# A change to a kernel

A Trainium2 kernel in raw Bass. Each change is traced through the code before it is run; then its result is given, and at the end why.

## The inputs

From the reference program:

~~~python
kernel_name = 'mk_seq_postln_d2_jaxref_r8_17c5dd'
~~~

The reference program's inputs, by name, type and shape:

~~~text
L0_attn_x: float32 [4, 512, 128]
L0_attn_Wq: float32 [128, 128]
L0_attn_bq: float32 [128]
L0_attn_Wk: float32 [128, 32]
L0_attn_bk: float32 [32]
L0_attn_Wv: float32 [128, 32]
L0_attn_bv: float32 [32]
L0_attn_ln_g: float32 [128]
L0_attn_ln_b: float32 [128]
L0_attn_Wo: float32 [128, 128]
L0_attn_bo: float32 [128]
L0_ffn_gate_w: float32 [8, 128]
L0_ffn_w1: float32 [8, 128, 704]
L0_ffn_w2: float32 [8, 704, 128]
L0_ffn_w3: float32 [8, 128, 704]
L1_attn_Wq: float32 [128, 64]
L1_attn_Wk: float32 [128, 64]
L1_attn_Wv: float32 [128, 128]
L1_ffn_W1: float32 [128, 512]
L1_ffn_b1: float32 [512]
L1_ffn_quantum_phases: float32 [512]
L1_ffn_quantum_weights_real: float32 [512]
L1_ffn_quantum_weights_imag: float32 [512]
L1_ffn_W2: float32 [512, 128]
L1_ffn_b2: float32 [128]
~~~

## The kernel

This version passes the check below. Parts that the changes do not touch are left out, as marked.

~~~python
from contextlib import ExitStack
import numpy as np
import concourse.bass as bass
from concourse import mybir
FP32 = mybir.dt.float32
FP32R = mybir.dt.float32r
BF16 = mybir.dt.bfloat16
I32 = mybir.dt.int32
ALU = mybir.AluOpType
ACT = mybir.ActivationFunctionType
AX = mybir.AxisListType
P = 128
B, S, D = 4, 512, 128
NT = S // P
H, G, HD = 4, 4, 8
NH = H * G
KV = H * HD
PARTS = 3
TERMS = PARTS * PARTS
ROWS = 96
E, FF0 = 4, 704
FULL = FF0 // P
TAIL = FF0 - FULL * P
NM = E * FF0 // P
DQ = 64
FF1 = 512
NF = FF1 // P
EPS = 1e-5
NEG = -1e30
SCALE0 = float(HD) ** -0.5
# ... lines 31 to 37 left out
MAX_GROUPS = [(qt, h0, hn) for qt, hn in ((0, 4), (1, 2), (2, 1), (3, 1)) for h0 in range(0, NH, 2 * hn)]
TILE_GROUPS = [[j for j, (qt, _, _) in enumerate(MAX_GROUPS) if qt == t] for t in range(NT)]
UNITS = [(t, kb, pair) for t in range(NT) for kb in [t] + list(range(t)) for pair in range(H // 2)]
# ... lines 41 to 44 left out
LAST_STEP = [max(n for n, (t, _) in enumerate(STEPS) if t == q) for q in range(NT)]
FIRST_UNIT = [min(n for n, (t, _, _) in enumerate(UNITS) if t == q) for q in range(NT)]
# ... lines 47 to 52 left out
X_BATCHES, X_BANKS, X_COL = ((0, 1, 2), (3,)), (7, 4), (0, 2)
NX = len(X_BATCHES)
STACK_FIRST = [("k", 0), ("k", 1)] + [("q", n) for n in range(4)]
STACK_BANKS = (4, 6, 4, 5, 6, 7)
EARLY_UNITS = 7
DOWN_BANKS = (5, 6, 7, 4)
W1_BANKS = [(0, 2, 7, 4)[m % 4] for m in range(NM)]
W3_BANKS = [(1, 3)[m % 2] if m < 8 else (3, 6, 1)[m % 3] for m in range(NM)]
W1_BEFORE = [max([k for k in range(m) if W1_BANKS[k] == W1_BANKS[m]], default=None) for m in range(NM)]
W3_BEFORE = [max([k for k in range(m) if W3_BANKS[k] == W3_BANKS[m]], default=None) for m in range(NM)]
GROUPS1 = [(0, 2), (2, 1), (3, 1)]
NB1 = len(GROUPS1)
# ... lines 65 to 71 stand in the diff
PV_AT = (3, 5, 7, 11, 11, 13, 17, 17, 19)
O_AT = (5, 9, 15)
Z_AT = (12, 18)
OUT_TILES_AT = 15
FILL = (8, 2)
LAST = B - 1
HALVES = ((0, 1), (2, 3))
TAIL_BANKS = ((0, 1, 2, 3), (5, 6, 7, 4))
TAIL_HIDDEN = ((1, 3), (4, 5))
TAIL_Y = (0, 6)
TAIL_GROUP_BANKS = (0, 5, 6)
TAIL_SOONER = {22: 0, 25: 1, 26: 2, 29: 3}
N_TAIL = 46
DOWN_PIECES = NT * E * 2
DOWN_FIRST, DOWN_SKIP = 2, (0, 11, 21)
DOWN_EARLY, DOWN_LATE = 21, 24
LN_STAGES = 4
# ... lines 89 to 95 stand in the diff
def slot(n):
    return NU - 1 - n % NU
class Chain:
    def __init__(self, eng, sem, per):
        self.eng, self.sem, self.per = eng, sem, per
    def begin(self, b):
        self.base, self.n = b * self.per, 0
    def mark(self, ins):
        self.n += 1
        ins.then_inc(self.sem, 1)
    def wait(self):
        self.eng.wait_ge(self.sem, self.base + self.n)
# ... lines 108 to 112 left out
def build(nc, x, Wq0, bq0, Wk0, bk0, Wv0, bv0, ln_g, ln_b, Wo0, bo0, gate_w, w1, w2, w3,
          Wq1, Wk1, Wv1, fW1, fb1, theta, w_real, w_imag, fW2, fb2, out):
    ctx = ExitStack()
    with ctx:
        def sb(name, shape, dt=FP32):
            return ctx.enter_context(nc.sbuf_tensor(name, shape, dt))
        def sem(name):
            return ctx.enter_context(nc.semaphore(name))
        ident = sb("ident", [P, P])
        ident_h = sb("ident_h", [P, P], BF16)
        zero_h = sb("zero_h", [P, P], BF16)
        future_h = sb("future_h", [P, 4, P], BF16)
        past_h = sb("past_h", [P, 4, P], BF16)
        before = sb("before", [P, E, E])
        wq0 = sb("wq0", [P, D])
        wk0 = sb("wk0", [P, KV])
        wv0 = sb("wv0", [P, KV])
        wo0 = sb("wo0", [P, D])
        vec_rows = sb("vec_rows", [N_VEC, P])
# ... lines 132 to 138 stand in the diff
        up_hi = [sb(f"up{n}_hi", [P, NM, P], FP32R) for n in range(2)]
        up_lo = [sb(f"up{n}_lo", [P, NM, P], FP32R) for n in range(2)]
        down = sb("down", [P, E * (FULL + 1), D])
        wq1 = sb("wq1", [P, 2, DQ])
        wk1 = sb("wk1", [P, 2, DQ])
        wv1 = sb("wv1", [P, D])
        f1 = sb("f1", [P, FF1])
        f1_hi = sb("f1_hi", [P, FF1], FP32R)
        f1_lo = sb("f1_lo", [P, FF1], FP32R)
        f2 = sb("f2", [P, NF, D])
        th = sb("th", [P, 8, NF])
        xin = sb("xin", [P, NT, D])
        xres = sb("xres", [P, NT, D])
        zT = sb("zT", [P, S])
        qparts = sb("qparts", [P, PARTS, S], BF16)
        kparts = sb("kparts", [KV, PARTS, S], BF16)
        q_head = sb("q_head", [P, NH, P], BF16)
        q_rest = sb("q_rest", [P, NH, S - P], BF16)
        kstack = sb("kstack", [P, H, S], BF16)
        vext = sb("vext", [P, NT, H, 32])
        negmax = sb("negmax", [P, NT, NH])
        nrest = sb("nrest", [P, NT, NH])
        nparts = sb("nparts", [P, NT, PARTS, NH], BF16)
        mparts = sb("mparts", [PARTS * NH, S], BF16)
# ... lines 163 to 165 left out
        stage = flat[:, 0:2 * E * FF0].rearrange("p (w e n) -> p w e n", w=2, e=E)
        staged = [(stage[:, w, :, 0:FULL * P], stage[:, w, :, FULL * P:FF0]) for w in range(2)]
        n_q, n_k = PARTS * NH * TERMS * HD // 2, PARTS * H * TERMS * HD // 2
        sel = flat[:, 2 * E * FF0:2 * E * FF0 + n_q + n_k]
        sel_q = sel[:, 0:n_q].bitcast(BF16).rearrange("p (a h r) -> p a h r", a=PARTS, h=NH)
        sel_k = sel[0:KV, n_q:n_q + n_k].bitcast(BF16).rearrange("p (a h r) -> p a h r", a=PARTS, h=H)
        uT = sb("uT", [P, NT, S])
        rest = (uT[:, 0, :], uT[0:KV, 1, :])
        rden0 = sb("rden0", [P, NT, NH])
        att = sb("att", [P, NT, D])
        attn = sb("attn", [P, NT, D])
        res1 = att
        x1 = sb("x1", [P, NT, D])
# ... lines 179 to 181 left out
        lg = sb("lg", [P, NT, E])
        lgx = sb("lgx", [P, 4, NT, E])
        cmp4 = sb("cmp4", [P, 2, NT, E, E])
        lgs = sb("lgs", [P, NT])
        cw = sb("cw", [P, NT, E])
        silu = sb("silu", [P, 3, S])
        spare = sb("spare", [P, 3])
        res = sb("res", [P, NT, D])
        x2 = sb("x2", [P, NT, D])
# ... lines 191 to 203 left out
        x3 = sb("x3", [P, NT, D])
        actT = uT
        y = sb("y", [P, NT, D])
        xT = y[:].rearrange("p t d -> p (t d)")
        carry = sb("carry", [P, 1 + NQ])
        power = sb("power", [P, NT])
        stats = [sb(f"stats{n}", [P, NT, 6]) for n in range(2)]
        mv = [sb(f"mv{n}", [P, NT, 2]) for n in range(2)]
        ln_s = [sb(f"ln_s{n}", [P, 2, NT]) for n in range(2)]
        ps = ctx.enter_context(nc.psum_tensor("ps", [P, 8, 512], FP32))
        q_scr = [nc.dram_tensor(f"q_scr{n}", (PARTS, HD, NH, w), BF16, kind="Internal").ap()
                 for n, w in enumerate((P, S - P))]
# ... lines 216 to 221 stand in the diff
        q_late_in = sem("q_late_in")
        pe_stack = sem("pe_stack")
        act_stack = sem("act_stack")
        w_warm = sem("w_warm")
        w_in = sem("w_in")
        w_out = sem("w_out")
        w_f1 = sem("w_f1")
        w_up_in = [sem(f"w_up_in{w}") for w in range(2)]
        w_down_in = sem("w_down_in")
        w_pool = sem("w_pool")
        w_zero = sem("w_zero")
        w_cleared = sem("w_cleared")
        w_dve = sem("w_dve")
# ... lines 235 to 237 left out
        w_pe = sem("w_pe")
# ... lines 239 to 311 left out
        dve_act = sem("dve_act")
        dve_y = sem("dve_y")
        ch1 = sem("ch1")
        var_z, root_z = sem("var_z"), sem("root_z")
        var_x1, root_x1 = sem("var_x1"), sem("root_x1")
        var_x2, root_x2 = sem("var_x2"), sem("root_x2")
        var_x3, root_x3 = sem("var_x3"), sem("root_x3")
        var_y, root_y = sem("var_y"), sem("root_y")
        NG = len(MAX_GROUPS)
        block = ctx.enter_context(nc.Block())
        x_v = x.rearrange("b (t p) d -> b p t d", p=P)
# ... lines 323 to 330 stand in the diff
            return (TAIL_GROUP_BANKS if final(b) else (5, 6, 5))[n]
        Q_COLS = (slice(0, P), slice(P, S))
        q_stacks = (q_head, q_rest)
        def q_tile(t):
            return q_head[:] if t == 0 else q_rest[:, :, (t - 1) * P:t * P]
        def half_cols(h):
            return slice(h * 2 * P, (h + 1) * 2 * P)
        def half_angles(h):
            return silu[:, 0:2, :].rearrange("p a (c n) -> p (a c) n", c=2) if h == 0 else ang[:, :, 2 * P:4 * P]
        def first(b):
            return isinstance(b, int) and b == 0
# ... lines 342 to 349 left out
        def _(sp):
            def load(dst, src, done=w_in):
                sp.dma_start(dst, src).then_inc(done, 16)
# ... lines 353 to 356 left out
            def restack(b):
# ... lines 358 to 370 left out
                for scr, stack in zip(q_scr, q_stacks):
                    for c in range(PARTS):
                        sp.dma_start(stack[PARTS * HD * c:PARTS * HD * (c + 1)].rearrange("p h n -> p (h n)"),
                                     scr.rearrange("a d h n -> (a d) (h n)")).then_inc(qk_in, 16)
                for c in range(PARTS):
                    for a in range(PARTS):
                        r0 = HD * (PARTS * c + a)
                        sp.dma_start(kstack[r0:r0 + HD], k_scr[c]).then_inc(qk_in, 16)
            def restack_max(b):
                sp.wait_ge(act_mrow, 1 * b + NT)
                for n, stack in enumerate(q_stacks):
                    for a in range(PARTS):
                        sp.dma_start(stack[ROWS + a:ROWS + a + 1],
                                     mparts[NH * a:NH * (a + 1), Q_COLS[n]]).then_inc(m_in[n], 16)
            def restack_max_first(t):
                sp.wait_ge(act_mrow, t + 1)
                for a in range(PARTS):
                    sp.dma_start(q_tile(t)[ROWS + a:ROWS + a + 1],
                                 mparts[NH * a:NH * (a + 1), t * P:(t + 1) * P]).then_inc(m_first[t], 16)
            def store(b):
                sp.wait_ge(dve_y, 1 * b + 1)
# ... lines 392 to 415 stand in the diff
                else:
                    sp.wait_ge(dve_qk, 1)
                sp.dma_start(q_scr[1][a].rearrange("d h n -> h d n"), qparts[:, a, Q_COLS[1]]).then_inc(q_late_out, 16)
            sp.wait_ge(q_late_out, 16 * PARTS)
            sp.wait_ge(w_zero, 2)
            sp.wait_ge(w_cleared, 1)
# ... lines 422 to 427 stand in the diff
            load(f2[:], fW2.rearrange("(f p) d -> p f d", p=P))
            sp.wait_ge(w_pool, Z_DOWN)
            for e in range(E):
                n0 = e * (FULL + 1)
                sp.dma_start(down[:, n0:n0 + FULL, :],
                             w2[e, 0:FULL * P, :].rearrange("(j p) d -> p j d", p=P)).then_inc(w_down_in, 16)
                p0 = TAIL * (e % 2)
                sp.dma_start(down[p0:p0 + TAIL, n0 + FULL, :], w2[e, FULL * P:, :]).then_inc(w_down_in, 16)
            def element(b, more):
                if not first(b):
                    if more:
# ... lines 439 to 442 left out
            element(0, True)
            for b in range(1, B - 1):
                element(b, True)
                store(b - 1)
            element(B - 1, False)
            store(B - 2)
            for h, tiles in enumerate(HALVES):
                sp.wait_ge(dve_y, LAST + h + 1)
                sp.dma_start(out_v[LAST, :, span(tiles), :], y[:, span(tiles), :]).then_inc(y_out, 16)
            sp.wait_ge(y_out, 16 * (B + 1) + 1)
        @block.gpsimd
# ... lines 454 to 470 stand in the diff
                             pattern=[[0, 4], [1, P]], channel_multiplier=-1).then_inc(w_pool, 1)
# ... lines 472 to 479 stand in the diff
                if first(b):
                    pool.wait_ge(pe_proj, 1)
                else:
                    pool.wait_ge(dve_wo, NZ * b)
                gp.tensor_tensor(xres[:], xin[:], bo_r[:].unsqueeze(1).to_broadcast([P, NT, D]),
                                 ALU.add).then_inc(x_res, 1)
            def masks(b, units):
                for n in units:
                    pool.wait_ge(act_exp, NQ * b + n + 1)
                    gp.tensor_tensor(carry[:, n + 1:n + 2], carry[:, 0:1], carry[:, 0:1], ALU.add)
                    spot = probs[:, slot(n), :].rearrange("p (a q) -> p a q", q=P)
                    gp.affine_select(out=spot, in_=spot, compare_op=ALU.is_ge, fill=0.0, base=0,
                                     pattern=[[0, 2 * G], [1, P]], channel_multiplier=-1).then_inc(pool_mask, 1)
            def root(b, n, var_done, root_done, batches=(tuple(range(NT)),), k=0):
                tiles = span(batches[k])
                pool.wait_ge(var_done, len(batches) * b + k + 1)
                gp.tensor_tensor(ln_s[n][:, 1, tiles], ln_s[n][:, 0, tiles], power[:, tiles],
                                 ALU.pow).then_inc(root_done, 1)
            def residual_x3(b):
                pool.wait_ge(pe_x3, 1 * b + 1)
                gp.tensor_tensor(x3[:], x3[:], b2_r[:].unsqueeze(1).to_broadcast([P, NT, D]),
                                 ALU.add).then_inc(pool_x3, 1)
            pool.wait_ge(w_pool, Z_CONST)
            pool.wait_ge(y_out, 1)
            gp.memset(kstack[64:P].rearrange("p h n -> p (h n)").bitcast(FP32), 0.0)
            gp.memset(q_head[64:P].rearrange("p h n -> p (h n)").bitcast(FP32), 0.0)
            gp.memset(q_rest[64:P, NH // 2:NH].rearrange("p h n -> p (h n)").bitcast(FP32), 0.0).then_inc(w_zero, 1)
            pool.wait_ge(w_zero, 1)
            gp.memset(kstack[ROWS:ROWS + PARTS].rearrange("p h n -> p (h n)").bitcast(FP32),
# ... lines 509 to 511 left out
            for w in (1, 0):
# ... lines 513 to 517 left out
                gp.dma_start(stage[:, w], (w1, w3)[w][0:E].rearrange("e d n -> d e n")).then_inc(w_up_in[w], 16)
            for n, (w, part) in enumerate(((1, 0), (1, 1), (0, 0), (0, 1))):
# ... lines 520 to 523 left out
                for e in range(low.shape[1]):
                    last = gp.tensor_tensor(low[:, e], raw[:, e], high[:, e], ALU.subtract)
# ... lines 526 to 528 left out
            gp.tensor_tensor(f1_lo[:], f1[:], f1_hi[:].bitcast(FP32), ALU.subtract).then_inc(w_lo, 1)
# ... lines 530 to 551 left out
            pool.wait_ge(w_in, 16 * N_SMALL)
# ... lines 553 to 555 left out
            def tail_root(h, var_done, root_done):
                tiles = span(HALVES[h])
                pool.wait_ge(var_done, LAST + h + 1)
                gp.tensor_tensor(ln_s[1][:, 1, tiles], ln_s[1][:, 0, tiles], power[:, tiles],
                                 ALU.pow).then_inc(root_done, 1)
            def tail_residual(h):
                tiles = span(HALVES[h])
                pool.wait_ge(pe_x3, LAST + h + 1)
                gp.tensor_tensor(x3[:, tiles, :], x3[:, tiles, :], b2_r[:].unsqueeze(1).to_broadcast([P, 2, D]),
# ... lines 565 to 574 left out
        def _(act):
            sc = nc.scalar
            def xT_out(b):
                act.wait_ge(pe_proj, 4 * b + 1)
                if not (isinstance(b, int) and b < 3):
                    act.wait_ge(y_out, 16 * (b - 2) + 1)
                sc.activation(xT, ps[:, 0, :], ACT.Copy).then_inc(act_xT, 1)
            def load_table(func, n):
                sc.activation(spare[:, n:n + 1], ident[:, 0:1], func)
            def part(b, which, a):
                dst, src, bias = ((qparts, ps[:, 1, :], bq_c), (kparts, ps[0:KV, 2, :], bk_c[0:KV]))[which]
                if a == 0:
# ... lines 587 to 589 left out
                    sc.activation(dst[:, a, :], src, ACT.Identity, bias=bias).then_inc(act_part, 1)
                else:
                    act.wait_ge(dve_part, 3 * b + which + (1 if first(b) else 2))
                    sc.activation(dst[:, a, :], rest[which], ACT.Copy).then_inc(act_part, 1)
            def max_rows(b, t=None):
                if first(b):
                    act.wait_ge(pe_mrow, t + 1)
                    sc.activation(mparts[:, t * P:(t + 1) * P], ps[0:PARTS * NH, ROW_BANKS[t], 0:P],
                                  ACT.Copy).then_inc(act_mrow, 1)
                else:
                    act.wait_ge(pe_mrow, 1 * b + NT)
                    sc.activation(mparts[:], ps[0:PARTS * NH, 0, :], ACT.Copy).then_inc(act_mrow, 1)
            def exps(b, n):
# ... lines 603 to 610 left out
                sc.activation(probs[:, slot(n), :].rearrange("p (a n) -> p a n", a=2),
                              ps[:, pair:pair + 2, :], ACT.Exp, scale=SCALE0).then_inc(act_exp, 1)
            def zT_out(b, k):
                tiles = Z_BATCHES[k]
                act.wait_ge(pe_z, NZ * b + k + 1)
                sc.activation(zT[:, columns(tiles)], ps[:, Z_BANKS[k], columns(tiles, 0)], ACT.Identity, bias=lnb_c,
                              scale=lng_c).then_inc(act_zT, 1)
            def x1_hi_out(b, k):
# ... lines 619 to 622 left out
                sc.activation(x1_hi[:, columns(tiles)], ps[:, X_BANKS[k], columns(tiles, X_COL[k])],
                              ACT.Copy).then_inc(act_x1hi, 1)
            def x1T_out(b, k):
                tiles = X_BATCHES[k]
                act.wait_ge(dve_x1lo, NX * b + k + 1)
                sc.activation(x1T[:, columns(tiles)], ps[:, X_BANKS[k], columns(tiles, X_COL[k])],
                              ACT.Copy).then_inc(act_x1T, 1)
            def gate_tanh(b):
                act.wait_ge(dve_lg, 2 * b + 2)
                sc.activation(lgx[:, 3], lgx[:, 2], ACT.Tanh).then_inc(act_gate, 1)
            def silus(b, m):
# ... lines 634 to 636 left out
                sc.activation(silu[:, m % 3, :], ps[:, W1_BANKS[m], :], ACT.Silu).then_inc(act_silu, 1)
            def qk1_out(b):
                act.wait_ge(pe_x2, 4 * b + 2)
                sc.activation(q1[:], ps[:, 6, :], ACT.Copy).then_inc(act_qk1, 1)
                act.wait_ge(pe_x2, 4 * b + 3)
                sc.activation(k1a[:], ps[:, 5, :], ACT.Copy).then_inc(act_qk1, 1)
                sc.activation(k1b[64:P, :], ps[64:P, 5, :], ACT.Copy).then_inc(act_qk1, 1)
            def v1_out(b):
                act.wait_ge(pe_x2, 4 * b + 4)
                sc.activation(four[:, 1, :], ps[:, 6, :], ACT.Copy).then_inc(act_v1, 1)
            def exp1(b, n):
# ... lines 648 to 652 left out
                for t in range(t0, t0 + nt):
                    w = (t + 1) * P
                    last = sc.activation(prob1[n][:, col:col + w], ps[:, bank1(b, n), col:col + w], ACT.Exp,
# ... lines 656 to 659 left out
            def x3_out(b):
                act.wait_ge(pe_x3, 1 * b + 1)
                sc.activation(x3_hi[:], ps[:, 6, :], ACT.Copy).then_inc(act_x3, 1)
            def hidden1_out(b, f):
                act.wait_ge(pe_h1, NF * b + f + 1)
                sc.activation(actT[:, f, :], ps[:, 5 + f % 2, :], ACT.Identity, bias=fb1_c[:, f:f + 1])
                sc.activation(ang[:, f, :], ps[:, 5 + f % 2, :], ACT.Identity, bias=th[:, 0, f:f + 1],
                              scale=0.1 / TWO_PI).then_inc(act_h1, 1)
            def sines(b, f):
                act.wait_ge(dve_ang, NF * b + f + 1)
                sc.activation(ang[:, f, :], ang[:, f, :], ACT.Sin, scale=TURN).then_inc(act_sin, 1)
# ... lines 671 to 681 stand in the diff
            act.wait_ge(w_zero, 2)
            act.wait_ge(w_cleared, 1)
            highs = ((1, 0), (1, 1), (0, 0), (0, 1))
            for n, (which, part_of) in enumerate(STACK_FIRST):
                act.wait_ge(pe_stack, n + 1)
                if which == "k":
                    dst = kstack[0:TERMS * HD, 2 * part_of:2 * part_of + 2, :]
                    made = ps[0:TERMS * HD, STACK_BANKS[n]:STACK_BANKS[n] + 2, :]
                else:
                    dst = q_head[0:TERMS * HD, G * part_of:G * (part_of + 1), :]
                    made = ps[0:TERMS * HD, STACK_BANKS[n], :].rearrange("p (h n) -> p h n", n=P)
                sc.activation(dst, made, ACT.Copy).then_inc(act_stack, 1)
            for n, (w, piece) in enumerate(highs):
                if n == 1:
                    max_rows(0, 0)
                if n == 2:
                    act.wait_ge(w_dve, W_TURNS)
                    sc.activation(th[:, 4:6, :], th[:, 2:4, :], ACT.Sin, scale=TURN).then_inc(w_act, 1)
                    load_table(ACT.Exp, 1)
                act.wait_ge(w_up_in[w], 16)
                sc.activation(up_parts(up_hi[w])[piece], staged[w][piece], ACT.Copy).then_inc(w_hi, 1)
            act.wait_ge(w_f1, 16)
            sc.activation(f1_hi[:], f1[:], ACT.Copy).then_inc(w_hi, 1)
            def element(b, more, back):
# ... lines 706 to 729 left out
                if more:
                    xT_out(b + 1)
# ... lines 732 to 763 left out
            def tail_qk1_out(h):
                c, (_, q_bank, k_bank, _) = half_cols(h), TAIL_BANKS[h]
                act.wait_ge(pe_x2, 4 * LAST + 4 * h + 2)
                sc.activation(q1[:, c], ps[:, q_bank, 0:2 * P], ACT.Copy).then_inc(act_qk1, 1)
                act.wait_ge(pe_x2, 4 * LAST + 4 * h + 3)
                sc.activation(k1a[:, c], ps[:, k_bank, 0:2 * P], ACT.Copy).then_inc(act_qk1, 1)
                sc.activation(k1b[64:P, c], ps[64:P, k_bank, 0:2 * P], ACT.Copy).then_inc(act_qk1, 1)
            def tail_v1_out(h):
                act.wait_ge(pe_x2, 4 * LAST + 4 * h + 4)
                sc.activation(four[:, 1, half_cols(h)], ps[:, TAIL_BANKS[h][3], 0:2 * P], ACT.Copy).then_inc(act_v1, 1)
            def tail_x3_out(h):
                act.wait_ge(pe_x3, LAST + h + 1)
                sc.activation(x1_hi[:, half_cols(h)], ps[:, TAIL_BANKS[h][2], 0:2 * P], ACT.Copy).then_inc(act_x3, 1)
            def tail_hidden_out(h, f):
                act.wait_ge(pe_h1, NF * (LAST + h) + f + 1)
                made = ps[:, TAIL_HIDDEN[h][f % 2], 0:2 * P]
                sc.activation(half_angles(h)[:, f, :], made, ACT.Identity, bias=th[:, 0, f:f + 1],
                              scale=0.1 / TWO_PI)
                sc.activation(actT[:, f, half_cols(h)], made, ACT.Identity, bias=fb1_c[:, f:f + 1]).then_inc(act_h1, 1)
            def tail_sines(h, f):
                act.wait_ge(dve_ang, NF * (LAST + h) + f + 1)
                a = half_angles(h)[:, f, :]
                sc.activation(a, a, ACT.Sin, scale=TURN).then_inc(act_sin, 1)
            def tail_rectify(h, f):
                dst = actT[:, f, half_cols(h)]
                act.wait_ge(dve_act, NF * (LAST + h) + f + 1)
                sc.activation(dst, dst, ACT.Relu).then_inc(act_relu, 1)
# ... lines 791 to 794 left out
            sc.activation(probT1[0][:, 0:3 * P], ps[:, bank1(LAST, 0), 0:3 * P], ACT.Copy).then_inc(act_pT, 1)
            act.wait_ge(pe_x2, 4 * LAST + 4 + 1)
            sc.activation(x2T[:, half_cols(1)], ps[:, TAIL_BANKS[1][0], 0:2 * P], ACT.Copy).then_inc(act_x2T, 1)
# ... lines 798 to 825 left out
        def _(pe):
            mm, tr = nc.tensor.matmul, nc.tensor.transpose
            def split3(dst, hi, lo, vhi, vlo):
                mm(dst, hi, vhi, start=True, stop=False)
                mm(dst, hi, vlo, start=False, stop=False)
                return mm(dst, lo, vhi, start=False, stop=True)
            def cols(t):
                return slice(t * P, (t + 1) * P)
            def project(b):
                pe.wait_ge(x_in, 16 * b + 16)
                for t in range(NT):
                    last = tr(ps[:, 0, cols(t)], xin[:, t, :], ident[:])
                last.then_inc(pe_proj, 1)
            def project_qk(b, which):
                pe.wait_ge(act_xT, 1 * b + 1)
                dst, w = ((ps[:, 1, :], wq0), (ps[0:KV, 2, :], wk0))[which]
                mm(dst, w[:], xT, start=True, stop=True).then_inc(pe_proj, 1)
            def project_v(b):
                for t in range(NT):
                    last = mm(ps[:, 3, KV * t:KV * (t + 1)], xT[:, cols(t)], wv0[:], start=True, stop=True)
                last.then_inc(pe_proj, 1)
            def keep_clock(n, bank):
                for _ in range(n):
                    mm(ps[:, bank, 0:P], ident[:], ident[:], start=True, stop=True)
            def scores_for_max(b, j):
# ... lines 851 to 858 left out
                for half in range(2):
                    bank = ps[:, pair + half, 0:hn * n].rearrange("p (h n) -> p h n", h=hn)
                    mm(bank[:, :, qt * P:n], ident_h[:], future_h[:, 0:hn, :], start=True, stop=False,
                       skip_group_check=True)
                    for k in range(hn):
                        h = h0 + half * hn + k
                        last = mm(bank[:, k, :], q_tile(qt)[0:ROWS, h, :], kstack[0:ROWS, h % H, 0:n],
                                  start=False, stop=True, skip_group_check=True)
                last.then_inc(pe_max, 1)
            def stack_first(n):
                which, part_of = STACK_FIRST[n]
                if n == 0:
                    pe.wait_ge(dve_qk, 2)
                    pe.wait_ge(w_sel, 7)
                if n >= 2:
                    pe.wait_ge(act_stack, 1 + (n - 2) // 2)
                if which == "k":
                    for i in range(2):
                        for a in range(PARTS):
                            last = mm(ps[0:TERMS * HD, STACK_BANKS[n] + i, :], sel_k[:, a, 2 * part_of + i, :],
                                      kparts[:, a, :], start=(a == 0), stop=(a == PARTS - 1))
                else:
                    for i in range(G):
                        for a in range(PARTS):
                            last = mm(ps[0:TERMS * HD, STACK_BANKS[n], cols(i)], sel_q[:, a, G * part_of + i, :],
                                      qparts[:, a, 0:P], start=(a == 0), stop=(a == PARTS - 1))
                last.then_inc(pe_stack, 1)
            def transpose_max(b, t=None):
                if first(b):
# ... lines 888 to 894 left out
                    mm(ps[0:PARTS * NH, ROW_BANKS[t], 0:P], nparts[:, t].rearrange("p a h -> p (a h)"), ident_h[:],
                       start=True, stop=True).then_inc(pe_mrow, 1)
                else:
                    pe.wait_ge(dve_mrow, 1 * b + NT)
                    for t in range(NT):
                        last = mm(ps[0:PARTS * NH, 0, cols(t)], nparts[:, t].rearrange("p a h -> p (a h)"),
                                  ident_h[:], start=True, stop=True)
                    last.then_inc(pe_mrow, 1)
            def exact_unit(b, n):
# ... lines 904 to 923 left out
                for i in range(2):
                    h = 2 * heads + i
                    bank = ps[:, pair + i, :].rearrange("p (g q) -> p g q", g=G)
                    if masked:
                        mm(bank, ident_h[:], past_h[:], start=True, stop=False, skip_group_check=True)
                    last = mm(bank, kstack[:, h, cols(kb)], q_tile(t)[:, h::H, :], start=not masked, stop=True,
                              skip_group_check=True)
                last.then_inc(pe_unit, 1)
            def values(b, n):
# ... lines 933 to 950 left out
                for h in range(H):
                    last = mm(ps[32 * h:32 * h + 32, PV_BANKS[t], :], vext[:, kb, h, :],
# ... lines 953 to 955 left out
            def transpose_o(b, t):
                pe.wait_ge(dve_uT, NT * b + t + 1)
                for g in range(G):
                    last = tr(ps[:, PV_BANKS[t], cols(g)], uT[:, t, cols(g)], ident[:])
                last.then_inc(pe_o, 1)
            def transpose_z(b, k):
                pe.wait_ge(dve_z, NZ * b + k + 1)
                for i, t in enumerate(Z_BATCHES[k]):
                    last = tr(ps[:, Z_BANKS[k], cols(i)], attn[:, t, :], ident[:])
                last.then_inc(pe_z, 1)
            def project_out(b, k):
                nt = len(Z_BATCHES[k])
                pe.wait_ge(act_zT, NZ * b + k + 1)
                for i, t in enumerate(Z_BATCHES[k]):
                    last = mm(ps[:, Z_BANKS[k], cols(nt + i)], zT[:, cols(t)], wo0[:], start=True, stop=True)
                last.then_inc(pe_out, 1)
            def transpose_x1(b, k):
                pe.wait_ge(dve_x1, NZ * b + (2, 3)[k])
                for i, t in enumerate(X_BATCHES[k]):
                    last = tr(ps[:, X_BANKS[k], cols(X_COL[k] + i)], x1[:, t, :], ident[:])
                last.then_inc(pe_x1, 1)
            def gate(b):
                pe.wait_ge(act_x1T, NX * b + NX)
                for t in range(NT):
                    last = mm(ps[:, 4, E * t:E * (t + 1)], x1T[:, cols(t)], gateT, start=True, stop=True)
# ... lines 981 to 1000 left out
            def experts_down(b, n):
                t, e, half = n // (2 * E), n // 2 % E, n % 2
                if t == 0:
                    e, half = n % E, n // E
                if n == 0:
                    pe.wait_ge(dve_hid, NM * b + OUT_AT + 2)
                elif n == E:
                    pe.wait_ge(dve_hid, NM * (b + 1))
                for j in ((0, 1, 2), (3, 4, 5))[half]:
                    last = mm(ps[:, DOWN_BANKS[t], cols(e)], hidT[:, EXPERT_TILES[e][j], cols(t)],
                              down[:, e * (FULL + 1) + j, :], start=(e == 0 and j == 0),
                              stop=(j == FULL), skip_group_check=True)
                if e == E - 1 and half:
                    last.then_inc(pe_down, 1)
            def project1(b, k):
                if k == 0:
                    pe.wait_ge(dve_x2, 1 * b + 1)
                    for t in range(NT):
                        last = tr(ps[:, 5, cols(t)], x2[:, t, :], ident[:])
                    last.then_inc(pe_x2, 1)
                elif k == 1:
                    pe.wait_ge(dve_x2T, 1 * b + 1)
                    for bank, w in ((6, wq1), (5, wk1)):
                        mm(ps[:, bank, :], w[:].rearrange("p a d -> p (a d)"), x2T[:], start=True,
                           stop=True).then_inc(pe_x2, 1)
                else:
                    pe.wait_ge(dve_q1, 1 * b + 1)
                    for t in range(NT):
                        last = mm(ps[:, 6, cols(t)], x2T[:, cols(t)], wv1[:], start=True, stop=True)
                    last.then_inc(pe_x2, 1)
            def scores1(b, n):
# ... lines 1032 to 1043 left out
                for t in range(t0, t0 + nt):
                    w = (t + 1) * P
                    dst = ps[:, bank1(b, n), col:col + w]
                    mm(dst, q1[:, cols(t)], k1a[:, 0:w], start=True, stop=False)
                    mm(dst, q1[:, cols(t)], k1b[:, 0:w], start=False, stop=False)
                    last = mm(dst[:, t * P:w], ident_h[:], future_h[:, 0, :], start=False, stop=True)
                    col += w
                last.then_inc(pe_s1, 1)
            def transpose_p1(b, n):
                t0, nt = GROUPS1[n]
                pe.wait_ge(act_p1, NB1 * b + n + 1)
                for k in range(sum(t + 1 for t in range(t0, t0 + nt))):
                    last = tr(ps[:, bank1(b, n), cols(k)], prob1[n][:, cols(k)], ident[:])
                last.then_inc(pe_pT, 1)
            def values1(b, n):
# ... lines 1059 to 1066 left out
                for t in range(t0, t0 + nt):
                    for kb in range(t + 1):
                        last = mm(ps[:, bank1(b, n), cols(t - t0)], probT1[n][:, cols(k)], v1[:, kb, :],
# ... lines 1070 to 1072 left out
            def transpose_x3(b):
                pe.wait_ge(dve_x3, 1 * b + 1)
                for t in range(NT):
                    last = tr(ps[:, 6, cols(t)], x3[:, t, :], ident[:])
# ... lines 1077 to 1081 left out
                    pe.wait_ge(act_h1, NF * b + f - 1)
                split3(ps[:, 5 + f % 2, :], f1_hi[:, cols(f)], f1_lo[:, cols(f)],
                       x3_hi[:], x3_lo[:]).then_inc(pe_h1, 1)
            def output1(b, f):
                if f == 0:
                    pe.wait_ge(act_h1, NF * b + 3)
                pe.wait_ge(act_relu, NF * b + f + 1)
                for t in range(NT):
                    last = mm(ps[:, 5, cols(t)], actT[:, f, cols(t)], f2[:, f, :], start=(f == 0 and t == 0),
                              stop=(f == NF - 1), skip_group_check=True)
                if f == NF - 1:
                    last.then_inc(pe_y, 1)
# ... lines 1094 to 1110 stand in the diff
                pe.wait_ge(dve_part, 3)
                pe.wait_ge(act_stack, 4)
                scores_for_max(0, TILE_GROUPS[0][0])
                stack_first(5)
                pe.wait_ge(act_stack, 6)
                scores_for_max(0, TILE_GROUPS[0][1])
                pe.wait_ge(q_late_in, 16 * PARTS)
                for k, j in enumerate(TILE_GROUPS[1]):
                    scores_for_max(0, j)
                    if k == 1:
                        transpose_max(0, 0)
                for k, j in enumerate(TILE_GROUPS[2]):
# ... lines 1123 to 1128 left out
                for k, j in enumerate(TILE_GROUPS[3]):
# ... lines 1130 to 1166 left out
            def element(b, more, back):
# ... lines 1168 to 1170 left out
                else:
                    pieces = iter(range(DOWN_EARLY))
                    for _ in range(DOWN_FIRST):
# ... lines 1174 to 1236 left out
                if first(b):
                    pe.wait_ge(w_in, 16 * N_SMALL)
                    pe.wait_ge(w_down_in, 16 * 2 * E)
# ... lines 1240 to 1243 left out
            def tail_x2T(h):
                pe.wait_ge(dve_x2, LAST + h + 1)
                for i, t in enumerate(HALVES[h]):
                    last = tr(ps[:, TAIL_BANKS[h][0], cols(i)], x2[:, t, :], ident[:])
                last.then_inc(pe_x2, 1)
            def tail_qk(h):
# ... lines 1250 to 1253 left out
                for bank, w in ((TAIL_BANKS[h][1], wq1), (TAIL_BANKS[h][2], wk1)):
                    mm(ps[:, bank, 0:2 * P], w[:].rearrange("p a d -> p (a d)"), x2T[:, half_cols(h)], start=True,
                       stop=True).then_inc(pe_x2, 1)
            def tail_v(h):
                for i, t in enumerate(HALVES[h]):
                    last = mm(ps[:, TAIL_BANKS[h][3], cols(i)], x2T[:, cols(t)], wv1[:], start=True, stop=True)
                last.then_inc(pe_x2, 1)
            def tail_x3T(h):
                pe.wait_ge(dve_x3, LAST + h + 1)
                for i, t in enumerate(HALVES[h]):
                    last = tr(ps[:, TAIL_BANKS[h][2], cols(i)], x3[:, t, :], ident[:])
# ... lines 1265 to 1272 left out
            def tail_output(h, f):
                pe.wait_ge(act_relu, NF * (LAST + h) + f + 1)
                for i, t in enumerate(HALVES[h]):
                    last = mm(ps[:, TAIL_Y[h], cols(i)], actT[:, f, cols(t)], f2[:, f, :], start=(f == 0 and i == 0),
# ... lines 1277 to 1323 left out
        def _(dve):
# ... lines 1325 to 1365 left out
            def part_rest(b, which, a):
                dst, src, bias = ((qparts, ps[:, 1, :], bq_c), (kparts, ps[0:KV, 2, :], bk_c[0:KV]))[which]
# ... lines 1368 to 1374 left out
            def values_in(b):
# ... lines 1376 to 1378 left out
                ve.tensor_tensor(vext[:, :, :, 0:HD],
                                 ps[:, 3, 0:NT * KV].rearrange("p (t h d) -> p t h d", t=NT, h=H),
                                 bv_r[:].rearrange("p (a h d) -> p a h d", a=1, h=H).to_broadcast([P, NT, H, HD]),
# ... lines 1382 to 1403 left out
            def divide(b, t):
                dve.wait_ge(pe_o, NT * b + t + 1)
                heads = ps[:, PV_BANKS[t], :].rearrange("p (h c) -> p h c", c=32)
                front.link(ve.reciprocal(rden0[:, t, :], heads[:, :, HD]))
                ve.tensor_tensor(att[:, t, :].rearrange("p (h c) -> p h c", c=HD), heads[:, :, 0:HD],
                                 rden0[:, t, :].unsqueeze(2).to_broadcast([P, NH, HD]),
# ... lines 1410 to 1440 left out
            def gate_choice(b, k):
                other = lg[:].unsqueeze(2).to_broadcast([P, NT, E, E])
                own = lg[:].unsqueeze(3).to_broadcast([P, NT, E, E])
                if k == 0:
                    dve.wait_ge(pe_gate, 1 * b + 1)
                    ve.tensor_copy(lg[:].rearrange("p t e -> p (t e)"), ps[:, 4, 0:NT * E]).then_inc(dve_lg, 1)
# ... lines 1447 to 1452 left out
                if k == 2:
                    front.mark(ve.tensor_tensor(cmp4[:, 1].rearrange("p t e j -> p t (e j)"),
                                                cmp4[:, 1].rearrange("p t e j -> p t (e j)"),
                                                before[:].rearrange("p e j -> p (e j)").unsqueeze(1)
                                                .to_broadcast([P, NT, E * E]), ALU.mult))
# ... lines 1458 to 1467 left out
                elif k == 8:
                    ve.tensor_tensor(lgx[:, 2], lg[:], lgs[:].unsqueeze(2).to_broadcast([P, NT, E]),
# ... lines 1470 to 1480 left out
            def mix(b, tiles):
# ... lines 1482 to 1484 left out
                for e in range(E):
                    for t in tiles:
# ... lines 1487 to 1489 left out
                        ins = ve.scalar_tensor_tensor(res[:, t, :], ps[:, DOWN_BANKS[t], e * D:(e + 1) * D],
                                                      cw[:, t, e:e + 1], src[:, t, :], ALU.mult, ALU.add)
                    if e < E - 1:
# ... lines 1493 to 1533 left out
            def attend1(b, n):
# ... lines 1535 to 1538 left out
                for t in range(t0, t0 + nt):
                    last = ve.scalar_tensor_tensor(res[:, t, :], ps[:, bank1(b, n), (t - t0) * D:(t - t0 + 1) * D],
# ... lines 1541 to 1573 left out
            def prepare(half):
                k = [1 if half == 0 else W_TURNS]
                def step(ins):
                    k[0] += 1
                    ins.then_inc(w_dve, 1)
                    dve.wait_ge(w_dve, k[0])
                if half == 0:
                    step(ve.tensor_scalar(th[:, 6, :], theta_c, 1.0 / TWO_PI, None, ALU.mult))
                    step(ve.tensor_scalar(th[:, 6, :], th[:, 6, :], ROUND, ROUND, ALU.add, ALU.subtract))
                    step(ve.scalar_tensor_tensor(th[:, 7, :], th[:, 6, :], -PI_C1, theta_c, ALU.mult, ALU.add))
                    step(ve.scalar_tensor_tensor(th[:, 7, :], th[:, 6, :], -PI_C2, th[:, 7, :], ALU.mult, ALU.add))
                    step(ve.tensor_scalar(th[:, 7, :], th[:, 7, :], 1.0 / TWO_PI, 0.5, ALU.mult, ALU.min))
                    step(ve.tensor_scalar(th[:, 2, :], th[:, 7, :], -0.5, None, ALU.max))
                    step(ve.tensor_scalar(th[:, 7, :], th[:, 2, :], 0.25, None, ALU.add))
                    step(ve.tensor_scalar(th[:, 6, :], th[:, 7, :], ROUND, ROUND, ALU.add, ALU.subtract))
                    step(ve.tensor_tensor(th[:, 3, :], th[:, 7, :], th[:, 6, :], ALU.subtract))
                    assert k[0] == W_TURNS
                else:
                    dve.wait_ge(w_act, 1)
                    step(ve.tensor_tensor(th[:, 6, :], th[:, 5, :], w_real_c, ALU.mult))
                    step(ve.tensor_tensor(th[:, 7, :], th[:, 4, :], w_imag_c, ALU.mult))
# ... lines 1595 to 1622 stand in the diff
                prev = b - 1
                front.begin(b)
                if first(b):
                    firsts.begin(0)
                    for t in range(NT):
                        for k, j in enumerate(TILE_GROUPS[t]):
                            maxima(b, j)
                            for late, at in ((1, 4), (2, 1)):
                                if (t, k) == (late + 1, at):
                                    max_parts(b, firsts, TILE_GROUPS[late][-1] + 1, slice(late, late + 1))
                        if t == 0:
                            max_parts(b, firsts, TILE_GROUPS[t][-1] + 1, slice(0, 1))
# ... lines 1635 to 1729 left out
            def tail_mix(t):
# ... lines 1731 to 1733 left out
                for e in range(E):
                    ins = ve.scalar_tensor_tensor(res[:, t, :], ps[:, DOWN_BANKS[t], e * D:(e + 1) * D],
# ... lines 1736 to 1743 left out
            def tail_qk_halves(h):
                c, (_, q_bank, k_bank, _) = half_cols(h), TAIL_BANKS[h]
# ... lines 1746 to 1839 left out
def kernel(**inputs):
# ... lines 1841 to 1848 left out
    args.append(nc.dram_tensor("out_0", (B, S, D), FP32, kind="ExternalOutput").ap())
# ... lines 1850 to 1852 left out
~~~

## The check

Each version is built for the chip and then run in the instruction-level simulator with its race detector on. The run must end, and the outputs must be finite and agree with the reference within bounds. A version can fail by a data race, a semaphore race, a deadlock, NaN or inf, wrong values, a read of memory that it has not written, or a refusal by the build. The simulator fills memory that was never written with NaN and refuses most reads of bytes that still belong to an earlier tile.

## Change 1, to the kernel above

~~~diff
--- before.py
+++ after.py
@@ -65,7 +65,8 @@
 EXPERT_TILES = [[FULL * e + j for j in range(FULL)] + [E * FULL + e // 2] for e in range(E)]
 W_TURNS = 10
 N_WARM = 24
-N_HOLD = 30
+N_WAIT = 12
+N_HOLD = 16
 N_FRONT = 26
 N_BACK = 24
 X1, S1, T1, V1, A1 = (6, 8, 10), (11, 12, 19), (15, 16), (17,), (13, 14)
@@ -89,7 +90,7 @@
 X3_EARLY = 3
 OUT_AT = 17
 SIN_AT = 8
-N_VEC = 4 * NF + E + 4
+N_VEC = 4 * NF + E + 2
 def up_parts(tile):
     return (tile[:, 0:E * FULL, :].rearrange("p (e n) c -> p e (n c)", e=E),
             tile[:, E * FULL:NM, :].rearrange("p m (e c) -> p (m e) c", e=2))
@@ -132,7 +133,9 @@
         vecs = sb("vecs", [P, N_VEC])
         theta_c, w_real_c, w_imag_c, fb1_c = (vecs[:, NF * n:NF * (n + 1)] for n in range(4))
         gateT = vecs[:, 4 * NF:4 * NF + E]
-        bq_c, lng_c, lnb_c, bk_c = (vecs[:, 4 * NF + E + n:4 * NF + E + n + 1] for n in range(4))
+        lng_c, lnb_c = (vecs[:, 4 * NF + E + n:4 * NF + E + n + 1] for n in range(2))
+        bqk = sb("bqk", [P, 2])
+        bq_c, bk_c = bqk[:, 0:1], bqk[:, 1:2]
         bv_r = sb("bv_r", [P, KV])
         bo_r = sb("bo_r", [P, D])
         b2_r = sb("b2_r", [P, D])
@@ -216,6 +219,7 @@
         k_scr = nc.dram_tensor("k_scr", (PARTS, HD, H, S), BF16, kind="Internal").ap()
         w_first = sem("w_first")
         w_qk = sem("w_qk")
+        w_bias = sem("w_bias")
         w_v = sem("w_v")
         w_sel = sem("w_sel")
         q_late_out = sem("q_late_out")
@@ -323,8 +327,8 @@
         out_v = out.rearrange("b (t p) d -> b p t d", p=P)
         def row(ap, n):
             return ap.rearrange("(a n) -> a n", a=1).to_broadcast([P, n])
-        N_FIRST, N_SMALL = 9, 7
-        Z_DOWN, Z_CONST = 2, 9
+        N_FIRST, N_SMALL = 7, 7
+        Z_IDENT, Z_IDENT_H, Z_DOWN, Z_CONST = 3, 4, 5, 10
         def final(b):
             return isinstance(b, int) and b == B - 1
         def bank1(b, n):
@@ -392,24 +396,20 @@
                 sp.dma_start(out_v[bass.ds(b, 1)].rearrange("a p t d -> p (a t) d"), y[:]).then_inc(y_out, 16)
             load_x(0)
             load(wq0[:], Wq0, w_qk)
+            load(bq_c, bq0.rearrange("(p a) -> p a", a=1), w_bias)
             load(wk0[:], Wk0, w_qk)
+            load(bk_c[0:KV], bk0.rearrange("(p a) -> p a", a=1), w_bias)
+            load(wv0[:], Wv0, w_v)
+            load(bv_r[:], row(bv0, KV), w_v)
             sp.wait_ge(w_pool, 1)
             load(vec_rows[4 * NF:4 * NF + E, :], gate_w[0:E, :], w_first)
-            for n, v in enumerate((bq0, ln_g, ln_b, bk0)):
+            for n, v in enumerate((ln_g, ln_b)):
                 k = 4 * NF + E + n
                 load(vec_rows[k:k + 1, 0:v.shape[0]], v.rearrange("(a n) -> a n", a=1), w_first)
             for n, v in enumerate((theta, w_real, w_imag, fb1)):
                 load(vec_rows[NF * n:NF * (n + 1), :], v.rearrange("(f p) -> f p", p=P), w_first)
-            load(wv0[:], Wv0, w_v)
-            load(bv_r[:], row(bv0, KV), w_v)
             load(bo_r[:], row(bo0, D), w_out)
             load(wo0[:], Wo0, w_out)
-            load(f1[:], fW1, w_f1)
-            load(b2_r[:], row(fb2, D))
-            load(wv1[:], Wv1)
-            for half in range(2):
-                load(wq1[:, half, :], Wq1)
-                load(wk1[:, half, :], Wk1)
             for a in range(PARTS):
                 if a < PARTS - 1:
                     sp.wait_ge(act_part, 2 * a + 1)
@@ -422,6 +422,12 @@
             for c in range(PARTS):
                 sp.dma_start(q_rest[PARTS * HD * c:PARTS * HD * (c + 1)].rearrange("p h n -> p (h n)"),
                              q_scr[1].rearrange("a d h n -> (a d) (h n)")).then_inc(q_late_in, 16)
+            load(f1[:], fW1, w_f1)
+            load(b2_r[:], row(fb2, D))
+            load(wv1[:], Wv1)
+            for half in range(2):
+                load(wq1[:, half, :], Wq1)
+                load(wk1[:, half, :], Wk1)
             for t in range(NT):
                 restack_max_first(t)
             load_x(1)
@@ -454,17 +460,19 @@
         def _(pool):
             gp = nc.gpsimd
             gp.memset(vec_rows[:], 0.0).then_inc(w_pool, 1)
+            gp.memset(ident[:], 0.0).then_inc(w_pool, 1)
+            pool.wait_ge(w_pool, 2)
+            gp.affine_select(out=ident[:], in_=ident[:], compare_op=ALU.not_equal, fill=1.0, base=0,
+                             pattern=[[-1, P]], channel_multiplier=1).then_inc(w_pool, 1)
+            pool.wait_ge(w_pool, Z_IDENT)
+            gp.tensor_copy(ident_h[:], ident[:]).then_inc(w_pool, 1)
             gp.memset(down[:, FULL::FULL + 1, :], 0.0).then_inc(w_pool, 1)
-            pool.wait_ge(w_pool, 1)
-            gp.memset(ident[:], 0.0)
             gp.memset(future_h[:], 0.0)
             gp.memset(past_h[:], 0.0)
             gp.memset(before[:], 1.0)
             gp.memset(carry[:], 0.0)
             gp.memset(vext[:], 0.0).then_inc(w_pool, 1)
-            pool.wait_ge(w_pool, 3)
-            gp.affine_select(out=ident[:], in_=ident[:], compare_op=ALU.not_equal, fill=1.0, base=0,
-                             pattern=[[-1, P]], channel_multiplier=1).then_inc(w_pool, 1)
+            pool.wait_ge(w_pool, 6)
             gp.affine_select(out=future_h[:], in_=future_h[:], compare_op=ALU.is_ge, fill=NEG, base=0,
                              pattern=[[0, 4], [-1, P]], channel_multiplier=1).then_inc(w_pool, 1)
             gp.affine_select(out=past_h[:], in_=past_h[:], compare_op=ALU.is_ge, fill=NEG, base=0,
@@ -472,8 +480,6 @@
             gp.affine_select(out=before[:], in_=before[:], compare_op=ALU.is_gt, fill=0.0, base=0,
                              pattern=[[1, E], [-1, E]], channel_multiplier=0).then_inc(w_pool, 1)
             gp.memset(vext[:, :, :, HD:HD + 1], 1.0).then_inc(w_pool, 1)
-            pool.wait_ge(w_pool, 4)
-            gp.tensor_copy(ident_h[:], ident[:]).then_inc(w_pool, 1)
             gp.memset(power[:], -0.5)
             gp.memset(spare[:, 2:3], 0.0).then_inc(y_out, 1)
             def residual_x(b):
@@ -671,11 +677,21 @@
             def rectify(b, f):
                 act.wait_ge(dve_act, NF * b + f + 1)
                 sc.activation(actT[:, f, :], actT[:, f, :], ACT.Relu).then_inc(act_relu, 1)
-            xT_out(0)
+            act.wait_ge(w_pool, Z_IDENT)
             sc.activation(q_rest[64:P, 0:NH // 2].rearrange("p h n -> p (h n)").bitcast(FP32),
                           ident[64:P, 0:1].to_broadcast([64, NH // 4 * (S - P)]), ACT.Copy,
                           scale=0.0).then_inc(w_cleared, 1)
-            act.wait_ge(w_dve, 1)
+            act.wait_ge(w_sel, 1)
+            act.wait_ge(w_pool, Z_IDENT_H)
+            a = PARTS - 1
+            sc.activation(sel_q[:, a].rearrange("p h (c a d) -> p h c a d", c=PARTS, a=PARTS)[:, :, :, a, :],
+                          ident_h[:].rearrange("p (h d) -> p h d", h=NH).unsqueeze(2)
+                          .to_broadcast([P, NH, PARTS, HD]), ACT.Copy).then_inc(w_sel, 1)
+            sc.activation(sel_k[:, a].rearrange("p h (c a d) -> p h c a d", c=PARTS, a=PARTS)[:, :, a, :, :],
+                          ident_h[0:KV, 0:KV].rearrange("p (h d) -> p h d", h=H).unsqueeze(2)
+                          .to_broadcast([KV, H, PARTS, HD]), ACT.Copy).then_inc(w_sel, 1)
+            xT_out(0)
+            act.wait_ge(w_bias, 16 * 2)
             for a in range(2):
                 for which in range(2):
                     part(0, which, a)
@@ -1094,17 +1110,22 @@
             pe.wait_ge(w_warm, 1)
             for _ in range(N_WARM):
                 mm(ps[:, 7, 0:P], zero_h[:], zero_h[:], start=True, stop=True)
-            pe.wait_ge(w_pool, Z_CONST)
+            def fill(n):
+                for _ in range(n):
+                    mm(ps[:, 7, 0:P], zero_h[:], zero_h[:], start=True, stop=True)
+            pe.wait_ge(w_pool, Z_IDENT)
             project(0)
+            fill(N_WAIT)
             pe.wait_ge(w_qk, 16 * 2)
             project_qk(0, 0)
-            pe.wait_ge(w_first, 16 * N_FIRST)
-            tr(ps[:, 5, 0:N_VEC], vec_rows[:], ident[0:N_VEC, 0:N_VEC]).then_inc(w_pe, 1)
             project_qk(0, 1)
             pe.wait_ge(w_v, 32)
             project_v(0)
-            for _ in range(N_HOLD):
-                mm(ps[:, 7, 0:P], zero_h[:], zero_h[:], start=True, stop=True)
+            fill(N_WAIT)
+            pe.wait_ge(w_first, 16 * N_FIRST)
+            tr(ps[:, 3, NT * KV:NT * KV + N_VEC], vec_rows[:], ident[0:N_VEC, 0:N_VEC]).then_inc(w_pe, 1)
+            pe.wait_ge(w_pool, Z_CONST)
+            fill(N_HOLD)
             def first_tiles():
                 for n in range(5):
                     stack_first(n)
@@ -1595,28 +1616,29 @@
                     step(ve.tensor_tensor(th[:, 6, :], th[:, 6, :], th[:, 7, :], ALU.add))
                     step(ve.scalar_tensor_tensor(th[:, 0, :], fb1_c, 0.1 / TWO_PI, th[:, 2, :], ALU.mult, ALU.add))
                     step(ve.scalar_tensor_tensor(th[:, 1, :], th[:, 6, :], 0.1, w_imag_c, ALU.mult, ALU.mult))
-            def selectors():
-                ve.memset(sel[:], 0.0).then_inc(w_sel, 1)
-                dve.wait_ge(w_sel, 1)
-                dve.wait_ge(w_pool, Z_CONST)
-                for a in range(PARTS):
-                    ve.tensor_copy(sel_q[:, a].rearrange("p h (c a d) -> p h c a d", c=PARTS, a=PARTS)[:, :, :, a, :],
-                                   ident_h[:].rearrange("p (h d) -> p h d", h=NH).unsqueeze(2)
-                                   .to_broadcast([P, NH, PARTS, HD])).then_inc(w_sel, 1)
-                    ve.tensor_copy(sel_k[:, a].rearrange("p h (c a d) -> p h c a d", c=PARTS, a=PARTS)[:, :, a, :, :],
-                                   ident_h[0:KV, 0:KV].rearrange("p (h d) -> p h d", h=H).unsqueeze(2)
-                                   .to_broadcast([KV, H, PARTS, HD])).then_inc(w_sel, 1)
+            def selectors(a):
+                ve.tensor_copy(sel_q[:, a].rearrange("p h (c a d) -> p h c a d", c=PARTS, a=PARTS)[:, :, :, a, :],
+                               ident_h[:].rearrange("p (h d) -> p h d", h=NH).unsqueeze(2)
+                               .to_broadcast([P, NH, PARTS, HD])).then_inc(w_sel, 1)
+                ve.tensor_copy(sel_k[:, a].rearrange("p h (c a d) -> p h c a d", c=PARTS, a=PARTS)[:, :, a, :, :],
+                               ident_h[0:KV, 0:KV].rearrange("p (h d) -> p h d", h=H).unsqueeze(2)
+                               .to_broadcast([KV, H, PARTS, HD])).then_inc(w_sel, 1)
             firsts = Chain(dve, ch_first, (NT - 1) * PARTS)
             ve.memset(zero_h[:], 0.0).then_inc(w_warm, 1)
-            selectors()
-            dve.wait_ge(w_first, 16 * N_FIRST)
-            dve.wait_ge(w_pe, 1)
-            ve.tensor_copy(vecs[:], ps[:, 5, 0:N_VEC]).then_inc(w_dve, 1)
-            dve.wait_ge(w_dve, 1)
+            ve.memset(sel[:], 0.0).then_inc(w_sel, 1)
+            dve.wait_ge(w_sel, 1)
+            dve.wait_ge(w_pool, Z_IDENT_H)
+            for a in range(PARTS - 1):
+                selectors(a)
+            dve.wait_ge(w_bias, 16 * 2)
             part_rest(0, 0, 1)
             part_rest(0, 1, 1)
             part_rest(0, 0, 2)
             part_rest(0, 1, 2)
+            dve.wait_ge(w_pe, 1)
+            ve.tensor_copy(vecs[:], ps[:, 3, NT * KV:NT * KV + N_VEC]).then_inc(w_dve, 1)
+            dve.wait_ge(w_dve, 1)
+            dve.wait_ge(w_pool, Z_CONST)
             values_in(0)
             prepare(0)
             def element(b, more, has_back):
~~~

### Trace

1. The diff in order.
 - Constants: `N_WAIT = 12`, `N_HOLD` 30 to 16, `N_VEC` 24 to 22.
 - Tiles: `lng_c, lnb_c` stay in `vecs`; `bq_c, bk_c` move to a new `bqk` [128, 2]. A new semaphore `w_bias` appears.
 - `N_FIRST` 9 to 7; `Z_IDENT, Z_IDENT_H, Z_DOWN, Z_CONST = 3, 4, 5, 10`.
 - sync: bias DMAs on `w_bias`; `wv0`/`bv_r` earlier; `f1`, `b2_r`, `wv1`, `wq1`, `wk1` loads after the `q_rest` loads.
 - gpsimd: `ident` and `ident_h` made first.
 - scalar: clears `q_rest` before `xT_out(0)`, writes the third selector, waits on `w_bias`.
 - tensor: earlier `project(0)`, fills in bank 7, the vector transpose moves from bank 5 to bank 3 after `project_v`.
 - vector: two selectors instead of three, `vecs` copy after `part_rest`, `Z_CONST` wait before `values_in`.

2. Count `w_pool`. `vec_rows` memset 1, `ident` memset 2, `ident` select 3, `ident_h` copy 4, `down` memset 5, `vext` memset 6, `future_h` 7, `past_h` 8, `before` 9, `vext` ones 10. All four constants agree. The `ident` select waits for 2, the copy for 3, and the later selects and the ones memset for 6. The unmarked memsets of `future_h`, `past_h`, `before` and `carry` precede the sixth increment on one engine's FIFO; the value 6 covers them as 3 did before. The Trainium skill's GPSIMD page says consecutive Pool instructions are no barrier between cores, but each select works on the partitions of the memset before it, and the waits are there anyway.

3. Vector rows. `k = 4 * NF + E + n` gives rows 20 and 21 for `ln_g` and `ln_b`; `gate_w` fills 16 to 19; the four vectors fill 0 to 15. The DMAs on `w_first` number 1 + 2 + 4 = 7, equal to `N_FIRST`. `lng_c` and `lnb_c` are columns 20 and 21 of 22. The indices hold.

4. Bias operands. `bq0` has NH*HD = 128 values and lands as [128, 1]; `bk0` has 32 and lands in `bk_c[0:KV]`. Is the unwritten part of column 1 read? Both `part` and `part_rest` take `bk_c[0:KV]`, so partitions 32 to 127 stay unread. Both engines wait `16 * 2` on `w_bias`, which is the total of the two DMAs, so no partial count can satisfy it. Size: `vecs` shrinks by 8 bytes a partition and `bqk` adds 8.

5. Selectors. The `w_sel` increments are: memset 1, DVE a=0 two, DVE a=1 two, ACT a=2 two, total 7. PE waits `w_sel, 7`, the whole. Can a wait for 1 be met by something other than the memset? DVE's copies follow its own wait for 1, and ACT's copies follow ACT's wait for 1, so the first increment can only be the memset. Do ACT and DVE write common bytes? In `"p (a h r)"` each `a` is a contiguous block: for `sel_q` 16*72 = 1152 bf16 elements, for `sel_k` 4*72 = 288. The blocks 0, 1 and 2 are disjoint.

6. ACT operands. `sel_q[:, 2]` splits r=72 as (c 3, a 3, d 8); `[:, :, :, a, :]` leaves [128, 16, 3, 8], matching the broadcast of `ident_h`. For `sel_k`, `[:, :, a, :, :]` fixes c and leaves [32, 4, 3, 8], again matching. Each has a partition dim and three free dims, which the ISA's 4-D tensor layout holds, in SBUF. `ident_h` is ready: `act.wait_ge(w_pool, Z_IDENT_H)`. Copying 0 and 1 is exact. The earlier clear reads `ident[64:P, 0:1]` behind `Z_IDENT`.

7. PE start. `project(0)` reads `ident` after `Z_IDENT` and waits for `x_in` itself. The fills read `zero_h`, ready by `w_warm`, and write bank 7 on the same in-order engine that later uses it in `stack_first`. No printed reader touches bank 7 during the fills. `project_qk` writes banks 1 and 2, `project_v` bank 3 columns 0 to 127. Then the transpose waits `16 * 7` on `w_first` and writes bank 3 columns 128 to 149.

8. Does the new place in bank 3 spoil V? The Trainium skill's PSUM page says a `first_mm` clears bits, not data. The V matmuls are closed single groups, so their sums stay.

9. Does PE's transpose collide with a reader of bank 3? The `vecs` copy waits `w_pe` 1, attached to the transpose, and `values_in` comes after that copy on DVE. Therefore neither read can overlap the write, even though `values_in` would otherwise need only `project_v`.

10. What next writes bank 3? The old bank 5 copy was ahead of `dve_qk` 2; the new copy is after it. `stack_first` 0 to 4 touch banks 4 to 7 only. The score matmuls come after `pe.wait_ge(dve_part, 3)`. `part` in the first element waits `which + 1`, that is 1 and 2, and in later ones 3b+2 and 3b+3, so the third increment in the first element is that of `values_in`, whose closing line is left out. It follows the `vecs` copy, so the wait covers bank 3.

11. DVE waits that moved. `part_rest` reads `bias`, PSUM, and ACT's parts; the `w_bias` wait supplies the bias. `values_in` writes `vext`, and `dve.wait_ge(w_pool, Z_CONST)` precedes it, so memset and ones column are ordered. `bv_r` arrives on `w_v`, which PE awaits before `project_v`; the waits in `values_in` itself are left out, but neither the old `w_pe` nor the old `w_first` covered `bv_r`, so none was lost. `prepare(0)` starts at `w_dve` 1, after the copy and its wait, and reaches `W_TURNS` = 10.

12. ACT lost `w_dve` 1. Which of its reads use `vecs`? `zT_out` and the hidden outputs run later, past `act.wait_ge(w_dve, W_TURNS)`. The sines of `th` also sit behind it.

13. Is there a cycle? sync waits `act_part`, `dve_qk`, `q_late_out`, `w_zero` 2 and `w_cleared` before `f1`. `act_part` needs `w_bias` and `w_qk`, issued earlier; `w_zero` comes from gpsimd before `f1_lo`; `w_cleared` is early on ACT. `w_f1` is awaited by ACT only after its stack copies, whose inputs do not need `f1`. `restack_max_first` follows the `f1` load, so ACT can go on to the later `max_rows`. ACT's wait on `w_sel` needs only DVE's memset. No cycle.

14. Counts for `w_in`: `b2_r`, `wv1`, two `wq1`, two `wk1`, `f2` make 7 = `N_SMALL`. `down` loads wait 5, after the `down` memset.

15. Weighing: every new count closes. The riskiest access is the vector transpose in bank 3, closed by `dve.wait_ge(w_pe, 1)` on the read side and `pe.wait_ge(dve_part, 3)` on the next write. Left-out waits on `w_pool` or `w_sel` are the remaining doubt. The forecast is a pass.

Verdict before the run: it passes the check (chance of passing: 88 in 100).

### Result

The version passed the check. It also gave the right result on a Trainium2 chip.

## Why change 1 passed

A near version failed with a data race:

~~~text
PsumBankConflict: PSUM bank conflict (core 0): PE WRITE(ps) and the earlier DVE READ(ps) both use PSUM bank 5, partitions 0-31, and nothing orders them: the earlier instruction is DVE instruction #11 and engine PE is only synchronized with DVE instructions through #10.
Prior Instruction I-4304 : DVE TensorCopy wait:S[w_pe]>=1 out=[dt.float32@vecs_set:[[22, 128], [1, 22]]] in=[dt.float32@ps_set+2560:[[4096, 128], [1, 22]]]  update:S[w_dve]++1
[cut]
~~~

From that version to this one:

~~~diff
--- before.py
+++ after.py
@@ -1124,5 +1124,5 @@
             fill(N_WAIT)
             pe.wait_ge(w_first, 16 * N_FIRST)
-            tr(ps[:, 5, 0:N_VEC], vec_rows[:], ident[0:N_VEC, 0:N_VEC]).then_inc(w_pe, 1)
+            tr(ps[:, 3, NT * KV:NT * KV + N_VEC], vec_rows[:], ident[0:N_VEC, 0:N_VEC]).then_inc(w_pe, 1)
             pe.wait_ge(w_pool, Z_CONST)
             fill(N_HOLD)
@@ -1637,5 +1637,5 @@
             part_rest(0, 1, 2)
             dve.wait_ge(w_pe, 1)
-            ve.tensor_copy(vecs[:], ps[:, 5, 0:N_VEC]).then_inc(w_dve, 1)
+            ve.tensor_copy(vecs[:], ps[:, 3, NT * KV:NT * KV + N_VEC]).then_inc(w_dve, 1)
             dve.wait_ge(w_dve, 1)
             dve.wait_ge(w_pool, Z_CONST)
~~~

The fragile place is the relocated vector transpose and its reader. `ve.tensor_copy(vecs[:], ...)` now follows the four `part_rest` calls, so PE's `pe.wait_ge(dve_qk, 2)` in `stack_first(0)` likely no longer covers it; the increments of `dve_qk` are left out.

The near version kept the transpose in bank 5. `STACK_BANKS[0]` is 4 and the "k" branch writes `STACK_BANKS[n] + i`, so `stack_first(0)` writes banks 4 and 5. The message gives the missing edge: the copy is DVE #11, and PE is synchronized only through #10, likely the last `part_rest`. The message does not name the PE write; `stack_first(0)` is the likely one. Before the change, the copy preceded `part_rest` on DVE, which protected bank 5.

Here the transpose goes to `ps[:, 3, NT * KV:NT * KV + N_VEC]`, columns 128 to 149 of bank 3. The first five `stack_first` calls write banks 4, 5, 6 and 7 only. After them, `pe.wait_ge(dve_part, 3)` stands before any score matmul; its third increment is likely that of `values_in`, behind the copy on DVE. `dve.wait_ge(w_pe, 1)` orders the read after the transpose.

The deciding rule is the Trainium skill's PSUM page and the message: two engines on one bank and quadrant must be ordered.

The trace in hindsight. The forecast was right. Step 10 decided it: it saw that the copy had slipped behind `dve_qk` 2 and that `stack_first` 0 to 4 use only banks 4 to 7, leaving bank 3 free until `dve_part` 3. Step 9 closed the read side. The recounts agree: `w_pool` 3, 4, 5, 10; `w_first` 7; `w_sel` 7; `w_in` 7; `w_dve` 10; selector blocks of 1152 and 288. Step 10 rested on the left-out increment closing `values_in`, and step 11 on its left-out waits; the pass settles both for the simulator, and the chip gave the right result.

To carry over. When a PSUM read moves later on its engine, past the increment that the next writer of that bank waits for, find that writer and check that one of its waits still covers the read, or that the data now sits in a bank not written before such a wait.
